# A change to a kernel

A Trainium2 kernel in raw Bass for eight cores. Each change is traced through the code before it is run; then its result is given, and at the end why.

## The inputs

From the reference program:

~~~python
kernel_name = 'mk_adj_preln_d1_adj_r2_00ff48'
_drawn_inputs = setup_inputs
def setup_inputs(seed: int=0):
    np.random.seed(seed)
    _w = jnp.asarray
    def _rec_inputs():
        import jax
        import jax.numpy as jnp
        _gk = jax.random.key(seed)
        x = 7.22e-05 + 1 * jax.random.normal(jax.random.fold_in(_gk, 1), (4096, 512), jnp.float32)
        _w = (1.0 + jnp.arange(4096, dtype=jnp.float32)) ** (-0.5)
        _w = _w / _w.mean()
        _pij = jnp.clip(0.00390625 * _w[:, None] * _w[None, :], 0.0, 1.0)
        _a = jax.random.uniform(jax.random.fold_in(_gk, 2), (4096, 4096)) < _pij
        _af = _a.astype(jnp.float32)
        adj = _af
        return (x, adj)
    x, adj = _rec_inputs()
    def _L0_gnn_setup():
        import jax, jax.numpy as jnp
        import numpy as np
        N = 4096
        D = 512
        key = jax.random.key(seed)
        ks = jax.random.split(key, 13)
        w_scale = 1.0 / np.sqrt(D)
        inp = {'query': jax.random.normal(ks[0], (N, D), dtype=jnp.float32), 'key': jax.random.normal(ks[1], (N, D), dtype=jnp.float32), 'value': jax.random.normal(ks[2], (N, D), dtype=jnp.float32), 'adj_matrix': jax.random.randint(ks[3], (N, N), 0, 2).astype(jnp.float32), 'Wq': jax.random.normal(ks[4], (D, D), dtype=jnp.float32) * w_scale, 'bq': jax.random.normal(ks[5], (D,), dtype=jnp.float32) * 0.01, 'Wk': jax.random.normal(ks[6], (D, D), dtype=jnp.float32) * w_scale, 'bk': jax.random.normal(ks[7], (D,), dtype=jnp.float32) * 0.01, 'Wv': jax.random.normal(ks[8], (D, D), dtype=jnp.float32) * w_scale, 'bv': jax.random.normal(ks[9], (D,), dtype=jnp.float32) * 0.01, 'Wm': jax.random.normal(ks[10], (D, D), dtype=jnp.float32) * w_scale, 'bm': jax.random.normal(ks[11], (D,), dtype=jnp.float32) * 0.01}
        return inp
    _L0_gnn_all = _L0_gnn_setup()
    _L0_gnn_in = {k: v for k, v in _L0_gnn_all.items() if k in ('key', 'value', 'Wq', 'bq', 'Wk', 'bk', 'Wv', 'bv', 'Wm', 'bm')}
    del _L0_gnn_all
    return {'x': x, 'adj': adj, 'L0_gnn_key': _L0_gnn_in['key'], 'L0_gnn_value': _L0_gnn_in['value'], 'L0_gnn_Wq': _L0_gnn_in['Wq'], 'L0_gnn_bq': _L0_gnn_in['bq'], 'L0_gnn_Wk': _L0_gnn_in['Wk'], 'L0_gnn_bk': _L0_gnn_in['bk'], 'L0_gnn_Wv': _L0_gnn_in['Wv'], 'L0_gnn_bv': _L0_gnn_in['bv'], 'L0_gnn_Wm': _L0_gnn_in['Wm'], 'L0_gnn_bm': _L0_gnn_in['bm']}
def setup_inputs(seed=0):
    import zlib
    import numpy as np
    out = dict(_drawn_inputs(seed))
    spreads = {}
    factors = {'L0_gnn_bq': 59.222, 'L0_gnn_bk': 64.0, 'L0_gnn_bv': 6.173, 'L0_gnn_bm': 5.768}
    for name, (base, spread) in spreads.items():
        noise = np.random.default_rng([zlib.crc32(name.encode()), seed]).standard_normal(out[name].shape)
        drawn = base * np.exp(spread * noise) if base else spread * noise
        out[name] = jnp.asarray(drawn.astype(out[name].dtype))
    for name, factor in factors.items():
        out[name] = (out[name] * factor).astype(out[name].dtype)
    return out
~~~

## The kernel

This version passes the check below. Parts that the changes do not touch are left out, as marked.

~~~python
from contextlib import ExitStack
import concourse.bass as bass
from concourse import mybir
ALU = mybir.AluOpType
ACT = mybir.ActivationFunctionType
F32 = mybir.dt.float32
F32R = mybir.dt.float32r
U32 = mybir.dt.uint32
AX = mybir.AxisListType
P = 128
CORES = 8
N = 4096
D = 512
ROWS = N // CORES
T = ROWS // P
KC = D // P
CHUNK = 512
C = N // CHUNK
SUBS = CHUNK // P
PAIRS = N // P // 2
FIRST = 10
ITEM = KC * CHUNK
HALF = ITEM // 2
WM, WV, WQ, WK = range(4)
UNSPLIT = 3
OPENING = 768
RAW = 4
SLOTS = 6
PARTS = ((0, 0), (0, 1), (1, 0))
PIECES = 2 * PAIRS
WEIGHT_SPLITS = [(i, k) for k in range(UNSPLIT, KC) for i in (WM, WV)] + [(i, k) for i in (WQ, WK) for k in range(KC)]
ORDER = {piece: n + 1 for n, piece in enumerate(WEIGHT_SPLITS)}
EPS = 1e-5
NORM_BY_DVE, NORM_BY_ACT = (0, 2), (1, 3)
STORES = [(t, slice(0, D)) for t in range(T - 1)] + [(T - 1, slice(n * D // 2, (n + 1) * D // 2)) for n in range(2)]
SCORE_DIV = float(N) ** 0.5
THRESHOLD = 1e-5 * SCORE_DIV
PENALTY = 1e9 * SCORE_DIV
STEEP = float(2.0 ** 71)
HIGHEST = 3.0e38
def build(nc, x, opening, opening_rest, weights, stream, adj_chunks, vecs_in, bm, out):
    with ExitStack() as ctx:
        sb = lambda name, shape, dt=F32: ctx.enter_context(nc.sbuf_tensor(name, shape, dt))
        sem = lambda name: ctx.enter_context(nc.semaphore(name))
        scores = sb("scores", [P, 2 * PAIRS, ROWS])
        raw = sb("raw", [P, RAW, HALF])
        parts = sb("parts", [P, SLOTS, 2, HALF], F32R)
        rows = sb("rows", [P, 2, T, CHUNK])
        hq = sb("hq", [P, KC, 2, ROWS], F32R)
        turned = sb("turned", [P, KC, 2, ROWS], F32R)
        m_parts = sb("m_parts", [P, KC, 2, D], F32R)
        lowest = sb("lowest", [P, 2, ROWS])
        sums = sb("sums", [P, 2, ROWS])
        row_bc = sb("row_bc", [P, ROWS])
        out_bias = sb("out_bias", [P, D])
        ident = sb("ident", [P, P])
        ones = sb("ones", [P, P])
        ones_hi = sb("ones_hi", [P, P], F32R)
        vecs = sb("vecs", [P, 3, KC])
        steep_bias = sb("steep_bias", [P, 1])
        bn = sb("bn", [P, T, 6])
        mean_var = sb("mean_var", [P, T, 2])
        rstd = sb("rstd", [P, T])
        newton = sb("newton", [P, T])
        std = sb("std", [P, T])
        eps_bias = sb("eps_bias", [P, 1])
        bq_bk = sb("bq_bk", [P, 1])
        bq_bk_parts = sb("bq_bk_parts", [P, KC])
        row_low = sb("row_low", [P, T])
        row_sum = sb("row_sum", [P, T])
        duo = [ctx.enter_context(nc.psum_tensor(f"duo{i}", [P, 2, 512], F32)) for i in range(2)]
        solo = [ctx.enter_context(nc.psum_tensor(f"solo{i}", [P, 512], F32)) for i in range(4)]
        head_in = [[sem(f"head_in{i}_{k}") for k in range(KC)] for i in range(4)]
        opening_in = [sem(f"opening_in{n}") for n in range(3)]
        x_in = [sem(f"x_in{t}") for t in range(T)]
        raw_in = [sem(f"raw_in{s}") for s in range(RAW)]
        adj_in = [sem(f"adj_in{s}") for s in range(2)]
        vecs_here, bm_here, x_again, stored = sem("vecs_here"), sem("bm_here"), sem("x_again"), sem("stored")
        weight_hi, weight_lo, piece_hi, piece_lo = sem("weight_hi"), sem("weight_lo"), sem("piece_hi"), sem("piece_lo")
        ident_zero, ident_ready, ones_ready, eps_ready, root_there, pool_set = (
            sem(s) for s in ("ident_zero", "ident_ready", "ones_ready", "eps_ready", "root_there", "pool_set"))
# ... lines 82 to 87 left out
        qk_ready, qk_hi, qk_lo = sem("qk_ready"), sem("qk_hi"), sem("qk_lo")
        c_parts, c_row, c_here = sem("c_parts"), sem("c_row"), sem("c_here")
        seeded, pair_ready, scored, abs_done, steep, masked, low_done = (
            sem(s) for s in ("seeded", "pair_ready", "scored", "abs_done", "steep", "masked", "low_done"))
        ones_split, bias_parts, bias_hi, bias_lo, bias_ready, bias_added, x_biased = (
            sem(s) for s in ("ones_split", "bias_parts", "bias_hi", "bias_lo", "bias_ready", "bias_added", "x_biased"))
        low_joined, low_turned, low_spread, low_bc = (
            sem(s) for s in ("low_joined", "low_turned", "low_spread", "low_bc"))
        shifted, exped, p_hi, p_lo, p_used, summed = (
            sem(s) for s in ("shifted", "exped", "p_hi", "p_lo", "p_used", "summed"))
        low_kept, low_gap, fade_ready, first_done, faded, sums_faded = (
            sem(s) for s in ("low_kept", "low_gap", "fade_ready", "first_done", "faded", "sums_faded"))
        sum_joined, sum_turned, sums_ready = sem("sum_joined"), sem("sum_turned"), sem("sums_ready")
        att_ready, att_hi, att_lo = sem("att_ready"), sem("att_hi"), sem("att_lo")
        out_ready, rows_out = sem("out_ready"), sem("rows_out")
        def bank(n):
            return duo[n // 2][:, n % 2, :] if n < 4 else solo[n - 4][:, :]
        ATT = (5, 6, 7, 0)
        OUT = (1, 2, 3, 4, 6)
        SUM_BANK = ATT[0]
        def raw_weight(i, k):
            return scores[:, PAIRS + (2 * k + i if i in (WM, WV) else 4 * i + k), :]
        first_slices = scores[:, PAIRS:PAIRS + 2, :].rearrange("p a b -> p (a b)")
        first_wm = first_slices[:, 0:OPENING].rearrange("p (h c) -> p h c", h=2)[:, :, 0:D // 2]
        def first_wv(d):
            at = d * OPENING // 2 + D // 2 if d < 2 else OPENING + (d - 2) * P
            return first_slices[:, at:at + P]
        def weight_part(i, part, k):
            slot, at = (0, i) if i in (WM, WV) else ((1 if i == WQ else 3) + k // 2, k % 2)
            return parts[:, slot, part, at * CHUNK:(at + 1) * CHUNK]
        def piece_part(s, part):
            return parts[:, (s + 5) % SLOTS, part, :]
        def weight_ready(eng, i, k):
            eng.wait_ge(weight_hi, ORDER[i, k])
            eng.wait_ge(weight_lo, ORDER[i, k])
        def piece_ready(eng, s):
            eng.wait_ge(piece_hi, s + 1)
            eng.wait_ge(piece_lo, s + 1)
        def bias_split(part):
            return turned[:, 0, part, :]
        def pair_of(g):
            return scores[:, 2 * g:2 * g + 2, :]
        def slot_of(g, part):
            home = hq if g // 2 % 2 else turned
            return home[:, 2 * g % KC:2 * g % KC + 2, part, :]
        def p_part(j, part):
            home = hq if j // 4 % 2 else turned
            return home[:, j % KC, part, :]
        def steep_of(g):
            if g < PAIRS - 3:
                return pair_of(g + 2)
            half = (g - (PAIRS - 3)) % 2
            return rows[:, 0, 2 * half:2 * half + 2, :]
        def both(ap):
            return ap.unsqueeze(1).broadcast_to([P, 2, ROWS])
        with nc.Block() as block:
            @block.sync
            def _(sp):
                def load_weight(i, k):
                    sp.dma_start(raw_weight(i, k), weights[bass.ts(KC * i + k, P), :]).then_inc(head_in[i][k], 16)
                def load_x(t):
                    sp.dma_start(rows[:, 0, t, :], x[bass.ts(t, P), :]).then_inc(x_in[t], 16)
                def load_piece(s):
                    if s >= RAW:
                        piece_ready(sp, s - RAW)
                    sp.dma_start(raw[:, s % RAW, :], stream[bass.ts(s, P), :]).then_inc(raw_in[s % RAW], 16)
                def load_adj(c):
                    if c == 0:
                        sp.wait_ge(normed, len(NORM_BY_DVE))
                        sp.wait_ge(normed_too, len(NORM_BY_ACT))
                    elif c == 1:
                        sp.wait_ge(h_turned, KC)
                    else:
                        sp.wait_ge(scored, 2 * (c - 1))
                    sp.dma_start(rows[:, c % 2, :, :].rearrange("p t m -> p (t m)"),
                                 adj_chunks[bass.ts(c, P), :]).then_inc(adj_in[c % 2], 16)
                for n in range(2):
                    sp.dma_start(first_slices[:, n * OPENING // 2:(n + 1) * OPENING // 2],
                                 opening[bass.ts(n, P), :]).then_inc(opening_in[n], 16)
                sp.dma_start(first_slices[:, OPENING:2 * D], opening_rest).then_inc(opening_in[2], 16)
                load_x(0)
                load_weight(WM, 1)
                load_weight(WV, 1)
                for t in range(1, T):
                    load_x(t)
                for k in range(2, KC):
                    load_weight(WM, k)
                    load_weight(WV, k)
                for i in (WQ, WK):
                    for k in range(KC):
                        load_weight(i, k)
                sp.dma_start(vecs[:, :, :].rearrange("p v k -> p (v k)"), vecs_in).then_inc(vecs_here, 16)
                load_piece(0)
                load_piece(1)
                load_adj(0)
                sp.dma_start(out_bias[:, :], bm.partition_broadcast(P)).then_inc(bm_here, 16)
                load_piece(2)
                load_piece(3)
                load_adj(1)
                for s in range(RAW, PIECES):
                    load_piece(s)
                    if s % 2 == 0 and 2 <= s // 2 - 2 < C:
                        load_adj(s // 2 - 2)
                sp.wait_ge(masked, PAIRS)
                sp.dma_start(rows[:, 0, :, :], x.rearrange("(t p) d -> p t d", p=P)).then_inc(x_again, 16)
                for n, (t, cut) in enumerate(STORES):
                    sp.wait_ge(rows_out, n + 1)
                    sp.dma_start(out[bass.ts(t, P), cut], rows[:, 1, t, cut]).then_inc(stored, 16)
                sp.wait_ge(stored, 16 * len(STORES))
            @block.tensor
            def _(pe):
                def three(to, w, m, start, stop, seeds=False):
                    for n, (a, b) in enumerate(PARTS):
                        last = nc.tensor.matmul(to, w(a), m(b), start=start and n == 0, stop=stop and n == len(PARTS) - 1,
                                                skip_group_check=seeds)
                    return last
                def m_product(k):
                    for d in range(KC):
                        cut = slice(d * P, (d + 1) * P)
                        if k == 0:
                            if d != 1:
                                pe.wait_ge(opening_in[min(d, 2)], 16)
                            for h in range(2):
                                if d == 0 and h == 1:
# ... lines 212 to 240 left out
                for k in range(KC):
# ... lines 242 to 244 left out
                    for o in range(KC):
# ... lines 246 to 249 left out
                        if k == KC - 1:
                            last.then_inc(q_ready, 1)
                for k in range(KC):
                    weight_ready(pe, WK, k)
                    pe.wait_ge(q_hi, k + 1)
                    pe.wait_ge(q_lo, k + 1)
                    if k == KC - 2:
                        pe.wait_ge(c_parts, 1)
                        pe.wait_ge(ones_ready, 1)
                        nc.tensor.matmul(bank(3), ones[:, :], row_bc[:, :], start=True, stop=True).then_inc(c_row, 1)
                    for e in range(KC):
                        if k == 0:
                            pe.wait_ge(m_lo, e + 1)
                        last = three(bank(4 + e), lambda a: weight_part(WK, a, k)[:, e * P:(e + 1) * P],
                                     lambda b: turned[:, k, b, :], k == 0, k == KC - 1)
                        if k == KC - 1:
                            last.then_inc(qk_ready, 1)
                def score_block(g, half):
                    for k in range(KC):
                        if g == 0 and half == 0:
                            pe.wait_ge(qk_hi, k + 1)
                            pe.wait_ge(qk_lo, k + 1)
                        at = k * 2 * P + half * P
                        last = three(duo[g % 2][:, half, :], lambda a: piece_part(g, a)[:, at:at + P],
                                     lambda b: hq[:, k, b, :], False, k == KC - 1, seeds=True)
                    return last
                def turn_low(n, to, low):
                    pe.wait_ge(low_joined, n)
                    for t in range(T):
                        last = nc.tensor.transpose(bank(to)[:, t * P:(t + 1) * P], low[:, t * P:(t + 1) * P], ident[:, :])
                    last.then_inc(low_turned, 1)
                def spread_low(n, to, spread):
                    pe.wait_ge(low_spread, n)
                    for t in range(T):
                        last = nc.tensor.transpose(bank(to)[:, t * P:(t + 1) * P], spread[:, t * P:(t + 1) * P], ident[:, :])
                    last.then_inc(low_bc, 1)
                for g in range(PAIRS):
                    piece_ready(pe, g)
                    pe.wait_ge(seeded, g + 1)
                    score_block(g, 0)
                    if g == 3:
                        pe.wait_ge(ones_split, 1)
                        pe.wait_ge(bias_hi, 1)
                        pe.wait_ge(bias_lo, 1)
                        nc.tensor.matmul(bank(5), ones_hi[:, :], bias_split(0), start=True, stop=False)
                        nc.tensor.matmul(bank(5), ones_hi[:, :], bias_split(1), start=False, stop=True).then_inc(bias_ready, 1)
                    if g == FIRST + 2:
                        spread_low(1, 4, scores[:, 2 * PAIRS - 1, :])
                    score_block(g, 1).then_inc(pair_ready, 1)
                    if g == FIRST + 1:
                        turn_low(1, 6, scores[:, 2 * PAIRS - 2, :])
                def block_times_values(j, d, start, stop, seeds):
                    at = j % 2 * D + d * P
                    return three(bank(ATT[d]), lambda a: piece_part(PAIRS + j // 2, a)[:, at:at + P],
                                 lambda b: p_part(j, b), start, stop, seeds)
                pe.wait_ge(scored, PAIRS - 1)
                pe.wait_ge(bias_added, 1)
                for g in range(PAIRS):
# ... lines 308 to 310 left out
                    if g in (FIRST - 1, PAIRS - 1):
                        for d in range(KC):
                            for h in range(2):
                                last = block_times_values(2 * g + h, d, False, h == 1, g >= FIRST)
                            last.then_inc(first_done if g == FIRST - 1 else att_ready, 1)
                        continue
                    for h in range(2):
                        for d in range(KC):
                            if g == FIRST and h == 0:
                                pe.wait_ge(faded, d + 1)
                            last = block_times_values(2 * g + h, d, g == 0 and h == 0, False, g >= FIRST)
                        if g == 6 and h == 1:
                            pe.wait_ge(scored, PAIRS)
                            turn_low(2, 2, scores[:, 0, :])
                        if g == 7 and h == 0:
                            spread_low(2, 1, scores[:, 1, :])
                    last.then_inc(p_used, 1)
                pe.wait_ge(shifted, PAIRS)
                for n, (t, cut) in enumerate(STORES):
                    for k in range(KC):
                        if n == 0:
                            pe.wait_ge(att_hi, k + 1)
                            pe.wait_ge(att_lo, k + 1)
                        last = three(bank(OUT[n])[:, cut], lambda a: turned[:, k, a, t * P:(t + 1) * P],
                                     lambda b: m_parts[:, k, b, cut], k == 0, k == KC - 1)
                    last.then_inc(out_ready, 1)
                    if n == 0:
                        pe.wait_ge(sum_joined, 1)
                        for t in range(T):
                            last = nc.tensor.transpose(bank(SUM_BANK)[:, t * P:(t + 1) * P], scores[:, 2, t * P:(t + 1) * P],
                                                       ident[:, :])
                        last.then_inc(sum_turned, 1)
            @block.scalar
            def _(act):
                def weight_to_hi(i, k):
                    act.wait_ge(head_in[i][k], 16)
                    nc.scalar.activation(weight_part(i, 0, k), raw_weight(i, k), ACT.Copy).then_inc(weight_hi, 1)
                def used_up(eng, g):
                    if g >= FIRST - 1:
                        eng.wait_ge(first_done, KC)
                    eng.wait_ge(p_used, g + 1 if g < FIRST - 1 else g)
                def piece_to_hi(s):
                    act.wait_ge(raw_in[s % RAW], 16 * (s // RAW + 1))
                    if s == 1:
                        act.wait_ge(m_ready, KC)
                    elif 2 <= s < 4:
                        act.wait_ge(q_ready, KC)
                    elif 4 <= s < 6:
                        act.wait_ge(qk_ready, KC)
                    elif 6 <= s < SLOTS + PAIRS:
                        act.wait_ge(pair_ready, s - SLOTS + 1)
                    elif s >= SLOTS + PAIRS:
                        used_up(act, s - SLOTS - PAIRS)
                    nc.scalar.activation(piece_part(s, 0), raw[:, s % RAW, :], ACT.Copy).then_inc(piece_hi, 1)
                def seed(g):
                    if g >= 2:
                        act.wait_ge(scored, g - 1)
                    nc.scalar.activation(duo[g % 2][:, :, :], both(row_bc[:, :]), ACT.Copy).then_inc(seeded, 1)
                def steepen(g):
                    act.wait_ge(scored, g + 1)
                    if g >= 2:
                        act.wait_ge(masked, g - 1)
                    nc.scalar.activation(steep_of(g), pair_of(g), ACT.Abs).then_inc(abs_done, 1)
                    act.wait_ge(abs_done, g + 1)
                    nc.scalar.activation(steep_of(g), steep_of(g), ACT.Relu, bias=steep_bias[:, :], scale=-STEEP).then_inc(steep, 1)
                def exp_pair(g):
                    act.wait_ge(shifted, g + 1)
                    nc.scalar.activation(pair_of(g), pair_of(g), ACT.Exp, scale=-1.0 / SCORE_DIV).then_inc(exped, 1)
                def prob_hi(g):
                    act.wait_ge(exped, g + 1)
                    if g == 0:
                        act.wait_ge(qk_ready, KC)
                    elif g == 2:
                        act.wait_ge(pair_ready, PAIRS)
                    if g >= 4:
                        used_up(act, g - 4)
                    nc.scalar.activation(slot_of(g, 0), pair_of(g), ACT.Copy).then_inc(p_hi, 1)
                act.wait_ge(eps_ready, 1)
                nc.scalar.activation(std[:, 0:1], eps_bias[:, :], ACT.Sqrt).then_inc(root_there, 1)
                act.wait_ge(ones_ready, 1)
                nc.scalar.activation(ones_hi[:, :], ones[:, :], ACT.Copy).then_inc(ones_split, 1)
                act.wait_ge(root_there, 1)
                act.wait_ge(var_ready, T)
                nc.scalar.activation(std[:, :], mean_var[:, :, 1], ACT.Sqrt, bias=eps_bias[:, :]).then_inc(std_ready, 1)
                act.wait_ge(rstd_ready, 1)
                for t in NORM_BY_ACT:
                    nc.scalar.activation(rows[:, 1, t, :], rows[:, 0, t, :], ACT.Identity, bias=newton[:, t:t + 1],
# ... lines 398 to 420 left out
                piece_to_hi(3)
                act.wait_ge(c_row, 1)
                nc.scalar.activation(row_bc[:, :], bank(3), ACT.Copy).then_inc(c_here, 1)
                act.wait_ge(c_here, 1)
                seed(0)
                seed(1)
                for e in range(KC):
                    act.wait_ge(qk_ready, e + 1)
                    nc.scalar.activation(hq[:, e, 0, :], bank(4 + e), ACT.Copy).then_inc(qk_hi, 1)
                act.wait_ge(pool_set, 1)
                for i in range(PAIRS):
                    if i >= 1:
                        if i + 1 < PAIRS:
                            seed(i + 1)
                    if i >= FIRST + 4:
                        prob_hi(i - FIRST - 4)
                    if i >= 1:
                        steepen(i - 1)
                    if i >= FIRST + 3:
                        exp_pair(i - FIRST - 3)
                    piece_to_hi(i + 4)
                    if i == 1:
                        act.wait_ge(qk_ready, KC)
                        act.wait_ge(bias_parts, 1)
                        nc.scalar.activation(bias_split(0), sums[:, 1, :], ACT.Copy).then_inc(bias_hi, 1)
                steepen(PAIRS - 1)
                for g in range(PAIRS):
                    if g + 2 < PAIRS:
                        prob_hi(g + 2)
                    if g == 7:
                        act.wait_ge(low_bc, 2)
                        act.wait_ge(seeded, PAIRS)
                        nc.scalar.activation(row_bc[:, :], bank(1), ACT.Copy).then_inc(low_kept, 1)
                    if g + 3 < PAIRS:
                        exp_pair(g + 3)
                    if PAIRS + g + 4 < PIECES:
                        piece_to_hi(PAIRS + g + 4)
                    if g == 8:
                        act.wait_ge(low_gap, 1)
                        nc.scalar.activation(row_bc[:, :], row_bc[:, :], ACT.Exp, scale=-1.0 / SCORE_DIV).then_inc(fade_ready, 1)
                for k in range(KC):
                    act.wait_ge(att_ready, k + 1)
                    nc.scalar.activation(turned[:, k, 0, :], bank(ATT[k]), ACT.Copy).then_inc(att_hi, 1)
            @block.vector
            def _(dve):
                steps = [0]
                def link(ins):
                    steps[0] += 1
                    ins.then_inc(dve_step, 1)
                    dve.wait_ge(dve_step, steps[0])
                def less_hi(to, lo_sem, x, dt_hi):
                    nc.vector.tensor_tensor(to, x, dt_hi.bitcast(F32), ALU.subtract).then_inc(lo_sem, 1)
                def weight_to_lo(i, k):
                    dve.wait_ge(weight_hi, ORDER[i, k])
                    less_hi(weight_part(i, 1, k), weight_lo, raw_weight(i, k), weight_part(i, 0, k))
                def piece_to_lo(s):
                    dve.wait_ge(piece_hi, s + 1)
                    less_hi(piece_part(s, 1), piece_lo, raw[:, s % RAW, :], piece_part(s, 0))
# ... lines 479 to 521 left out
                for o in range(1, KC):
                    last = nc.vector.scalar_tensor_tensor(out=row_bc[:, :], in0=bank(o), scalar=vecs[:, 1, o:o + 1],
                                                          in1=row_bc[:, :], op0=ALU.mult, op1=ALU.add)
                    if o < KC - 1:
                        link(last)
                last.then_inc(c_parts, 1)
                to = sums[:, 1, :]
                link(nc.vector.tensor_scalar(to.rearrange("p (h c) -> p h c", h=2), first_wm, vecs[:, 2, 0:1], None, ALU.mult))
                for k in range(1, KC):
                    last = nc.vector.scalar_tensor_tensor(out=to, in0=raw_weight(WM, k), scalar=vecs[:, 2, k:k + 1], in1=to,
                                                          op0=ALU.mult, op1=ALU.add)
                    if k < KC - 1:
                        link(last)
                last.then_inc(bias_parts, 1)
                piece_to_lo(1)
                for e in range(KC):
                    dve.wait_ge(qk_hi, e + 1)
                    less_hi(hq[:, e, 1, :], qk_lo, bank(4 + e), hq[:, e, 0, :])
                piece_to_lo(2)
                def with_adj(g):
                    c = g // 2
                    dve.wait_ge(pair_ready, g + 1)
                    dve.wait_ge(adj_in[c % 2], 16 * (c // 2 + 1))
                    if g == PAIRS - 1:
                        dve.wait_ge(low_bc, 1)
                    if 2 <= g < PAIRS - 1:
                        dve.wait_ge(masked, g - 1)
                    nc.vector.tensor_tensor(pair_of(g), duo[g % 2][:, :, :], rows[:, c % 2, 2 * (g % 2):2 * (g % 2) + 2, :],
                                            ALU.mult).then_inc(scored, 1)
                def mask(g):
                    dve.wait_ge(steep, g + 1)
                    nc.vector.scalar_tensor_tensor(out=pair_of(g), in0=steep_of(g), scalar=PENALTY, in1=pair_of(g),
                                                   op0=ALU.min, op1=ALU.subtract).then_inc(masked, 1)
                def lower(g):
                    dve.wait_ge(masked, g + 1)
                    if g:
                        dve.wait_ge(low_done, g)
                    else:
                        dve.wait_ge(pool_set, 1)
                    nc.vector.tensor_tensor(lowest[:, :, :], lowest[:, :, :], pair_of(g), ALU.min).then_inc(low_done, 1)
                def join_low(g, to):
                    dve.wait_ge(low_done, g + 1)
                    nc.vector.tensor_tensor(to, lowest[:, 0, :], lowest[:, 1, :], ALU.min).then_inc(low_joined, 1)
                def low_of_rows(n, frm, to):
                    dve.wait_ge(low_turned, n)
                    link(nc.vector.tensor_reduce(row_low[:, :], bank(frm).rearrange("p (t m) -> p t m", t=T), AX.X, ALU.min))
                    nc.vector.tensor_copy(to.rearrange("p (t m) -> p t m", t=T),
                                          row_low[:, :].unsqueeze(2).broadcast_to([P, T, P])).then_inc(low_spread, 1)
                def shift(g):
                    first = g < FIRST
                    dve.wait_ge(low_bc, 1 if first else 2)
                    if not first:
                        dve.wait_ge(low_kept, 1)
                    dve.wait_ge(masked, g + 1)
                    nc.vector.tensor_tensor(pair_of(g), pair_of(g), both(bank(4 if first else 1)), ALU.subtract).then_inc(shifted, 1)
                def prob_lo(g):
                    dve.wait_ge(p_hi, g + 1)
                    less_hi(slot_of(g, 1), p_lo, pair_of(g), slot_of(g, 0))
                def add_up(g):
                    dve.wait_ge(exped, g + 1)
                    if g == 1:
                        dve.wait_ge(bias_ready, 1)
                    else:
                        dve.wait_ge(summed, g - 1)
                    if g == FIRST:
                        dve.wait_ge(sums_faded, 1)
                    nc.vector.tensor_tensor(sums[:, :, :], pair_of(0) if g == 1 else sums[:, :, :], pair_of(g),
                                            ALU.add).then_inc(summed, 1)
                def fade_sums():
                    dve.wait_ge(fade_ready, 1)
                    dve.wait_ge(summed, FIRST - 1)
                    nc.vector.tensor_tensor(sums[:, :, :], sums[:, :, :], both(row_bc[:, :]), ALU.mult).then_inc(sums_faded, 1)
                def fade(d):
                    dve.wait_ge(fade_ready, 1)
                    dve.wait_ge(first_done, d + 1)
                    nc.vector.tensor_tensor(bank(ATT[d]), bank(ATT[d]), row_bc[:, :], ALU.mult).then_inc(faded, 1)
                def att_to_lo(k):
                    dve.wait_ge(att_hi, k + 1)
                    less_hi(turned[:, k, 1, :], att_lo, bank(ATT[k]), turned[:, k, 0, :])
                for i in range(PAIRS):
                    if i >= 1:
                        with_adj(i - 1)
                    if i == FIRST + 2:
                        low_of_rows(1, 6, scores[:, 2 * PAIRS - 1, :])
                    if i >= 2:
                        mask(i - 2)
                        if i - 2 < FIRST:
                            lower(i - 2)
                    if i >= FIRST + 4:
                        prob_lo(i - FIRST - 4)
                    if i == FIRST + 1:
                        join_low(FIRST - 1, scores[:, 2 * PAIRS - 2, :])
                    if i == 2:
                        dve.wait_ge(bias_hi, 1)
                        less_hi(bias_split(1), bias_lo, sums[:, 1, :], bias_split(0))
                    if i == 4:
                        dve.wait_ge(bias_ready, 1)
                        dve.wait_ge(bm_here, 16)
                        nc.vector.tensor_tensor(out_bias[:, :], bank(5), out_bias[:, :], ALU.add).then_inc(bias_added, 1)
                    if i >= FIRST + 2:
                        shift(i - FIRST - 2)
                    piece_to_lo(i + 3)
                with_adj(PAIRS - 1)
                mask(PAIRS - 2)
                prob_lo(2)
                shift(4)
                piece_to_lo(PAIRS + 3)
                mask(PAIRS - 1)
                shift(5)
                prob_lo(3)
                lower(FIRST)
                piece_to_lo(PAIRS + 4)
                for g in range(2, 5):
                    shift(g + 4)
                    prob_lo(g + 2)
                    lower(FIRST + g - 1)
                    piece_to_lo(PAIRS + g + 3)
                shift(9)
                prob_lo(7)
                lower(PAIRS - 2)
                piece_to_lo(PAIRS + 8)
                add_up(1)
                lower(PAIRS - 1)
                join_low(PAIRS - 1, scores[:, 0, :])
                prob_lo(8)
                piece_to_lo(PAIRS + 9)
                low_of_rows(2, 2, scores[:, 1, :])
                prob_lo(9)
                piece_to_lo(PAIRS + 10)
                shift(10)
                shift(11)
                nc.vector.tensor_tensor(row_bc[:, :], bank(4), row_bc[:, :], ALU.subtract).then_inc(low_gap, 1)
                prob_lo(10)
                shift(12)
                piece_to_lo(PAIRS + 11)
                add_up(2)
                prob_lo(11)
                shift(13)
                fade(0)
                piece_to_lo(PAIRS + 12)
                fade(1)
                fade(2)
                fade(3)
                prob_lo(12)
                shift(14)
                piece_to_lo(PAIRS + 13)
                add_up(3)
                prob_lo(13)
                shift(15)
                piece_to_lo(PAIRS + 14)
                add_up(4)
                add_up(5)
                prob_lo(14)
                piece_to_lo(PAIRS + 15)
                add_up(6)
                add_up(7)
# ... lines 678 to 701 left out
                    dve.wait_ge(out_ready, n + 1)
                    nc.vector.scalar_tensor_tensor(out=rows[:, 1, t, cut], in0=bank(OUT[n])[:, cut], scalar=row_sum[:, t:t + 1],
                                                   in1=rows[:, 0, t, cut], op0=ALU.mult, op1=ALU.add).then_inc(rows_out, 1)
            @block.gpsimd
            def _(pool):
                nc.gpsimd.memset(eps_bias[:, :], EPS).then_inc(eps_ready, 1)
                nc.gpsimd.memset(ones[:, :], 1.0).then_inc(ones_ready, 1)
                nc.gpsimd.memset(ident[:, :], 0.0).then_inc(ident_zero, 1)
                pool.wait_ge(ident_zero, 1)
                nc.gpsimd.affine_select(out=ident[:, :], in_=ident[:, :], compare_op=ALU.not_equal, fill=1.0,
                                        base=0, pattern=[[-1, P]], channel_multiplier=1).then_inc(ident_ready, 1)
                nc.gpsimd.memset(steep_bias[:, :], STEEP * THRESHOLD)
                nc.gpsimd.memset(lowest[:, :, :], HIGHEST).then_inc(pool_set, 1)
def kernel(x, adj, L0_gnn_key, L0_gnn_value, L0_gnn_Wq, L0_gnn_bq, L0_gnn_Wk, L0_gnn_bk, L0_gnn_Wv, L0_gnn_bv,
           L0_gnn_Wm, L0_gnn_bm):
# ... lines 717 to 738 left out
    args = [nc.dram_tensor(k, a.shape, mb.dt.from_np(a.dtype), kind="ExternalInput").ap() for k, a in in_maps[0].items()]
    args.append(nc.dram_tensor("out", (ROWS, D), mb.dt.from_np(np.dtype("float32")), kind="ExternalOutput").ap())
# ... lines 741 to 744 left out
~~~

## The check

Each version is built for the chip and then run in the instruction-level simulator with its race detector on. The run must end, and the outputs must be finite and agree with the reference within bounds. A version can fail by a data race, a semaphore race, a deadlock, NaN or inf, wrong values, a read of memory that it has not written, or a refusal by the build. The simulator fills memory that was never written with NaN and refuses most reads of bytes that still belong to an earlier tile.

## Change 1, to the kernel above

~~~diff
--- before.py
+++ after.py
@@ -39,6 +39,7 @@
 STEEP = float(2.0 ** 71)
 HIGHEST = 3.0e38
 def build(nc, x, opening, opening_rest, weights, stream, adj_chunks, vecs_in, bm, out):
+    low_line = nc.dram_tensor("low_line", (ROWS,), F32, kind="Internal").ap()
     with ExitStack() as ctx:
         sb = lambda name, shape, dt=F32: ctx.enter_context(nc.sbuf_tensor(name, shape, dt))
         sem = lambda name: ctx.enter_context(nc.semaphore(name))
@@ -52,6 +53,7 @@
         lowest = sb("lowest", [P, 2, ROWS])
         sums = sb("sums", [P, 2, ROWS])
         row_bc = sb("row_bc", [P, ROWS])
+        first_low = sb("first_low", [P, ROWS])
         out_bias = sb("out_bias", [P, D])
         ident = sb("ident", [P, P])
         ones = sb("ones", [P, P])
@@ -91,8 +93,8 @@
             sem(s) for s in ("seeded", "pair_ready", "scored", "abs_done", "steep", "masked", "low_done"))
         ones_split, bias_parts, bias_hi, bias_lo, bias_ready, bias_added, x_biased = (
             sem(s) for s in ("ones_split", "bias_parts", "bias_hi", "bias_lo", "bias_ready", "bias_added", "x_biased"))
-        low_joined, low_turned, low_spread, low_bc = (
-            sem(s) for s in ("low_joined", "low_turned", "low_spread", "low_bc"))
+        low_joined, low_turned, low_spread, low_bc, low_known, low_lined, low_here = (
+            sem(s) for s in ("low_joined", "low_turned", "low_spread", "low_bc", "low_known", "low_lined", "low_here"))
         shifted, exped, p_hi, p_lo, p_used, summed = (
             sem(s) for s in ("shifted", "exped", "p_hi", "p_lo", "p_used", "summed"))
         low_kept, low_gap, fade_ready, first_done, faded, sums_faded = (
@@ -138,6 +140,8 @@
                 return pair_of(g + 2)
             half = (g - (PAIRS - 3)) % 2
             return rows[:, 0, 2 * half:2 * half + 2, :]
+        def by_tiles(tile):
+            return tile[:, :].rearrange("p (m t) -> p t m", t=T)
         def both(ap):
             return ap.unsqueeze(1).broadcast_to([P, 2, ROWS])
         with nc.Block() as block:
@@ -188,6 +192,11 @@
                     load_piece(s)
                     if s % 2 == 0 and 2 <= s // 2 - 2 < C:
                         load_adj(s // 2 - 2)
+                    if s == FIRST + 8:
+                        sp.wait_ge(low_known, 1)
+                        sp.dma_start(low_line.rearrange("(p t) -> p t", t=T), row_low[:, :]).then_inc(low_lined, 16)
+                        sp.wait_ge(low_lined, 16)
+                        sp.dma_start(first_low[:, :], low_line.partition_broadcast(P)).then_inc(low_here, 16)
                 sp.wait_ge(masked, PAIRS)
                 sp.dma_start(rows[:, 0, :, :], x.rearrange("(t p) d -> p t d", p=P)).then_inc(x_again, 16)
                 for n, (t, cut) in enumerate(STORES):
@@ -278,8 +287,8 @@
                     for t in range(T):
                         last = nc.tensor.transpose(bank(to)[:, t * P:(t + 1) * P], low[:, t * P:(t + 1) * P], ident[:, :])
                     last.then_inc(low_turned, 1)
-                def spread_low(n, to, spread):
-                    pe.wait_ge(low_spread, n)
+                def spread_low(to, spread):
+                    pe.wait_ge(low_spread, 1)
                     for t in range(T):
                         last = nc.tensor.transpose(bank(to)[:, t * P:(t + 1) * P], spread[:, t * P:(t + 1) * P], ident[:, :])
                     last.then_inc(low_bc, 1)
@@ -293,8 +302,6 @@
                         pe.wait_ge(bias_lo, 1)
                         nc.tensor.matmul(bank(5), ones_hi[:, :], bias_split(0), start=True, stop=False)
                         nc.tensor.matmul(bank(5), ones_hi[:, :], bias_split(1), start=False, stop=True).then_inc(bias_ready, 1)
-                    if g == FIRST + 2:
-                        spread_low(1, 4, scores[:, 2 * PAIRS - 1, :])
                     score_block(g, 1).then_inc(pair_ready, 1)
                     if g == FIRST + 1:
                         turn_low(1, 6, scores[:, 2 * PAIRS - 2, :])
@@ -319,11 +326,11 @@
                             if g == FIRST and h == 0:
                                 pe.wait_ge(faded, d + 1)
                             last = block_times_values(2 * g + h, d, g == 0 and h == 0, False, g >= FIRST)
-                        if g == 6 and h == 1:
+                        if g == 7 and h == 0:
                             pe.wait_ge(scored, PAIRS)
                             turn_low(2, 2, scores[:, 0, :])
-                        if g == 7 and h == 0:
-                            spread_low(2, 1, scores[:, 1, :])
+                        if g == 7 and h == 1:
+                            spread_low(1, scores[:, 1, :])
                     last.then_inc(p_used, 1)
                 pe.wait_ge(shifted, PAIRS)
                 for n, (t, cut) in enumerate(STORES):
@@ -432,12 +439,12 @@
                     if i >= 1:
                         if i + 1 < PAIRS:
                             seed(i + 1)
-                    if i >= FIRST + 4:
-                        prob_hi(i - FIRST - 4)
+                    if i >= FIRST + 5:
+                        prob_hi(i - FIRST - 5)
                     if i >= 1:
                         steepen(i - 1)
-                    if i >= FIRST + 3:
-                        exp_pair(i - FIRST - 3)
+                    if i >= FIRST + 4:
+                        exp_pair(i - FIRST - 4)
                     piece_to_hi(i + 4)
                     if i == 1:
                         act.wait_ge(qk_ready, KC)
@@ -445,14 +452,14 @@
                         nc.scalar.activation(bias_split(0), sums[:, 1, :], ACT.Copy).then_inc(bias_hi, 1)
                 steepen(PAIRS - 1)
                 for g in range(PAIRS):
-                    if g + 2 < PAIRS:
-                        prob_hi(g + 2)
-                    if g == 7:
-                        act.wait_ge(low_bc, 2)
+                    if g == 8:
+                        act.wait_ge(low_bc, 1)
                         act.wait_ge(seeded, PAIRS)
                         nc.scalar.activation(row_bc[:, :], bank(1), ACT.Copy).then_inc(low_kept, 1)
-                    if g + 3 < PAIRS:
-                        exp_pair(g + 3)
+                    if g + 1 < PAIRS:
+                        prob_hi(g + 1)
+                    if g + 2 < PAIRS:
+                        exp_pair(g + 2)
                     if PAIRS + g + 4 < PIECES:
                         piece_to_hi(PAIRS + g + 4)
                     if g == 8:
@@ -542,8 +549,6 @@
                     c = g // 2
                     dve.wait_ge(pair_ready, g + 1)
                     dve.wait_ge(adj_in[c % 2], 16 * (c // 2 + 1))
-                    if g == PAIRS - 1:
-                        dve.wait_ge(low_bc, 1)
                     if 2 <= g < PAIRS - 1:
                         dve.wait_ge(masked, g - 1)
                     nc.vector.tensor_tensor(pair_of(g), duo[g % 2][:, :, :], rows[:, c % 2, 2 * (g % 2):2 * (g % 2) + 2, :],
@@ -562,18 +567,27 @@
                 def join_low(g, to):
                     dve.wait_ge(low_done, g + 1)
                     nc.vector.tensor_tensor(to, lowest[:, 0, :], lowest[:, 1, :], ALU.min).then_inc(low_joined, 1)
-                def low_of_rows(n, frm, to):
+                def low_of_rows(n, frm):
                     dve.wait_ge(low_turned, n)
-                    link(nc.vector.tensor_reduce(row_low[:, :], bank(frm).rearrange("p (t m) -> p t m", t=T), AX.X, ALU.min))
+                    if n == 2:
+                        dve.wait_ge(low_lined, 16)
+                    nc.vector.tensor_reduce(row_low[:, :], bank(frm).rearrange("p (t m) -> p t m", t=T), AX.X,
+                                            ALU.min).then_inc(low_known, 1)
+                def widen_low(to):
+                    dve.wait_ge(low_known, 2)
                     nc.vector.tensor_copy(to.rearrange("p (t m) -> p t m", t=T),
                                           row_low[:, :].unsqueeze(2).broadcast_to([P, T, P])).then_inc(low_spread, 1)
                 def shift(g):
-                    first = g < FIRST
-                    dve.wait_ge(low_bc, 1 if first else 2)
-                    if not first:
+                    dve.wait_ge(masked, g + 1)
+                    if g < FIRST:
+                        dve.wait_ge(low_here, 16)
+                        for half in range(2):
+                            block = scores[:, 2 * g + half, :].rearrange("p (t m) -> p t m", t=T)
+                            last = nc.vector.tensor_tensor(block, block, by_tiles(first_low), ALU.subtract)
+                    else:
                         dve.wait_ge(low_kept, 1)
-                    dve.wait_ge(masked, g + 1)
-                    nc.vector.tensor_tensor(pair_of(g), pair_of(g), both(bank(4 if first else 1)), ALU.subtract).then_inc(shifted, 1)
+                        last = nc.vector.tensor_tensor(pair_of(g), pair_of(g), both(bank(1)), ALU.subtract)
+                    last.then_inc(shifted, 1)
                 def prob_lo(g):
                     dve.wait_ge(p_hi, g + 1)
                     less_hi(slot_of(g, 1), p_lo, pair_of(g), slot_of(g, 0))
@@ -602,13 +616,13 @@
                     if i >= 1:
                         with_adj(i - 1)
                     if i == FIRST + 2:
-                        low_of_rows(1, 6, scores[:, 2 * PAIRS - 1, :])
+                        low_of_rows(1, 6)
                     if i >= 2:
                         mask(i - 2)
                         if i - 2 < FIRST:
                             lower(i - 2)
-                    if i >= FIRST + 4:
-                        prob_lo(i - FIRST - 4)
+                    if i >= FIRST + 5:
+                        prob_lo(i - FIRST - 5)
                     if i == FIRST + 1:
                         join_low(FIRST - 1, scores[:, 2 * PAIRS - 2, :])
                     if i == 2:
@@ -618,57 +632,56 @@
                         dve.wait_ge(bias_ready, 1)
                         dve.wait_ge(bm_here, 16)
                         nc.vector.tensor_tensor(out_bias[:, :], bank(5), out_bias[:, :], ALU.add).then_inc(bias_added, 1)
-                    if i >= FIRST + 2:
-                        shift(i - FIRST - 2)
+                    if i >= FIRST + 3:
+                        shift(i - FIRST - 3)
                     piece_to_lo(i + 3)
                 with_adj(PAIRS - 1)
+                prob_lo(1)
                 mask(PAIRS - 2)
+                shift(3)
+                piece_to_lo(PAIRS + 3)
                 prob_lo(2)
+                mask(PAIRS - 1)
                 shift(4)
-                piece_to_lo(PAIRS + 3)
-                mask(PAIRS - 1)
-                shift(5)
-                prob_lo(3)
                 lower(FIRST)
                 piece_to_lo(PAIRS + 4)
-                for g in range(2, 5):
-                    shift(g + 4)
-                    prob_lo(g + 2)
+                for g in range(2, 6):
+                    prob_lo(g + 1)
+                    shift(g + 3)
                     lower(FIRST + g - 1)
                     piece_to_lo(PAIRS + g + 3)
-                shift(9)
                 prob_lo(7)
-                lower(PAIRS - 2)
-                piece_to_lo(PAIRS + 8)
-                add_up(1)
                 lower(PAIRS - 1)
                 join_low(PAIRS - 1, scores[:, 0, :])
+                shift(9)
+                piece_to_lo(PAIRS + 9)
                 prob_lo(8)
-                piece_to_lo(PAIRS + 9)
-                low_of_rows(2, 2, scores[:, 1, :])
+                add_up(1)
+                low_of_rows(2, 2)
+                widen_low(scores[:, 1, :])
+                piece_to_lo(PAIRS + 10)
                 prob_lo(9)
-                piece_to_lo(PAIRS + 10)
                 shift(10)
+                dve.wait_ge(low_kept, 1)
+                nc.vector.tensor_tensor(row_bc[:, :].rearrange("p (t m) -> p t m", t=T), by_tiles(first_low),
+                                        row_bc[:, :].rearrange("p (t m) -> p t m", t=T), ALU.subtract).then_inc(low_gap, 1)
                 shift(11)
-                nc.vector.tensor_tensor(row_bc[:, :], bank(4), row_bc[:, :], ALU.subtract).then_inc(low_gap, 1)
+                piece_to_lo(PAIRS + 11)
                 prob_lo(10)
                 shift(12)
-                piece_to_lo(PAIRS + 11)
-                add_up(2)
+                for d in range(KC):
+                    fade(d)
+                piece_to_lo(PAIRS + 12)
                 prob_lo(11)
                 shift(13)
-                fade(0)
-                piece_to_lo(PAIRS + 12)
-                fade(1)
-                fade(2)
-                fade(3)
+                piece_to_lo(PAIRS + 13)
+                add_up(2)
                 prob_lo(12)
                 shift(14)
-                piece_to_lo(PAIRS + 13)
+                piece_to_lo(PAIRS + 14)
                 add_up(3)
                 prob_lo(13)
                 shift(15)
-                piece_to_lo(PAIRS + 14)
                 add_up(4)
                 add_up(5)
                 prob_lo(14)
~~~

### Trace

1. The hunks, in order.
- `low_line`: a new DRAM line of 512 floats.
- `first_low`: a new SBUF tile [128, 512] fp32.
- New semaphores `low_known`, `low_lined`, `low_here`.
- New view `by_tiles`.
- SP, after piece 18: `row_low` to DRAM, then a broadcast to `first_low`.
- PE: the first spread to bank 4 is removed; the second turn moves to g=7 h=0 and its spread to g=7 h=1.
- ACT: `prob_hi` and `exp_pair` are one trip later; `low_kept` is at g=8 before `prob_hi(9)`.
- DVE: the `low_bc` wait leaves `with_adj(15)`; `low_of_rows` is split with `widen_low`; `shift` below FIRST becomes two instructions reading `first_low`; the tail is reordered.

2. SBUF space per partition.
- `scores` 65536, `raw` 16384, `parts` 49152, `rows` 16384, `hq` 16384, `turned` 16384, `m_parts` 16384: 196608.
- `lowest` 4096, `sums` 4096, `row_bc` 2048, `first_low` 2048, `out_bias` 2048: 210944.
- `ident`, `ones`, `ones_hi`: 1536, giving 212480.
- The small tiles: vecs 48, bn 96, mean_var 32, three of 4 and six of 16, 284 bytes in all, or 480 if each is rounded up to 32.
- The total is 212764 or 212960. The Trainium skill's SBUF page gives 224 KiB active less 16 KiB of descriptor scratch, which is 212992. It fits, with as little as 32 bytes to spare.

3. Does the DRAM round trip keep the index? `row_low[p, t]` is the minimum of row t*128+p and goes to `low_line[4p+t]`. `by_tiles` reads [t, m] at column 4m+t, which is `row_low[m, t]`, the value of row t*128+m. The block view "p (t m)" puts that row at the same place. The mapping is right, and all operands of the new shift are in SBUF.

4. Is the trip ordered? `low_of_rows(1, 6)` increments `low_known` to 1 and SP waits for 1. The store raises `low_lined` to 16, SP waits for it, and only then issues the broadcast. The DMA page asks for exactly such a wait, since two DMAs are not ordered by their queue. `shift(0)` waits for `low_here` 16. The second reduce waits for `low_lined` 16 before it overwrites `row_low`, and `widen_low` waits for `low_known` 2. These close.

5. Can SP block the pipeline at s=18? `load_piece(18)` needs piece 14 split, which DVE does at i=11. `load_adj(7)` needs `scored` 12, from i=12. `low_known` 1 also comes at i=12, from the turn at PE g=11 and the join at i=11. DVE first needs `low_here` at i=13. `load_piece(19)` then needs piece 15, split at i=12. There is no cycle.

6. The removed `low_bc` wait at `with_adj(15)`, which writes scores[30] and scores[31]. Scores[31] is no longer a spread tile. Scores[30] is read by the first turn, and DVE waited for `low_turned` 1 inside `low_of_rows(1, 6)` at i=12. That covers it.

7. The loops by hand. ACT runs `exp_pair(0)` at i=14, `exp_pair(1)` and `prob_hi(0)` at i=15, then `prob_hi(1)`, `exp_pair(2)` at g=0. DVE runs `shift(0)`, `shift(1)`, `shift(2)` at i=13, 14, 15. It runs `prob_lo(0)` at i=15, then `with_adj(15)`, `prob_lo(1)`, `mask(14)`, `shift(3)`. Each `shift(g)` is issued before DVE waits for what depends on it. Pieces 19 through 30 are each split once in the printed tail, and lowers 10 through 15 all come before `shift(10)`.

8. Does the late part stall? DVE's `low_of_rows(2, 2)` needs PE g=7 h=0, whose probabilities need `prob_lo(7)`, already issued. `widen_low` lets PE g=7 h=1 spread to bank 1. ACT g=8 then copies it, raises `low_kept`, and does `prob_hi(9)`. DVE next does `prob_lo(9)`, `shift(10)` and the gap. `fade` needs `first_done` from PE g=9, which needs `prob_lo(9)` and piece 25, both earlier. PE lines 308 to 310 are left out. Nothing printed forms a cycle.

9. `shift` below FIRST signals only on its second half. The skill calls VectorE's queue strict FIFO, and the printed wait follows the second instruction, so the first half's subtraction is issued and executed ahead of it. The page does not spell out completion for that pair, so a small doubt remains, subordinate to what follows.

10. Who uses pair 0 when scores[0] is reused as scratch? The new tail reads:
`lower(PAIRS - 1)`, `join_low(PAIRS - 1, scores[:, 0, :])`, `shift(9)`, `piece_to_lo(PAIRS + 9)`, `prob_lo(8)`, `add_up(1)`.
The body of `add_up` takes `pair_of(0) if g == 1`, which is scores[0] and scores[1]. Before the change `add_up(1)` stood ahead of the join; now it stands behind it. So `add_up(1)` reads scores[0] after `join_low` has written the row minima there. Scores[1] is still intact, since `widen_low` comes after.

11. Is that read at least ordered behind the write? `join_low` increments `low_joined`, and DVE never waits for it directly. The waits between are `masked` 10 and `low_here` (shift 9), `piece_hi` 26, `p_hi` 9, `exped` 2 and `bias_ready` 1.
- `piece_hi` 26 comes from ACT at g=5, which needs `p_used` 4.
- `p_hi` 9 comes from ACT at g=7, which needs `exped` 9 and `p_used` 5.
- PE waits for `low_joined` 2 only inside the turn at g=7, after `p_used` 7.

None of these depends on the join. The vector-engine page says the DRAIN does not make a same-engine read-after-write safe and that such an edge needs a semaphore. It also measured that one intervening DVE op removes the stale read on the chip, and here four stand between. That makes the stale read unlikely on silicon but adds no ordering a race detector could follow. The kernel itself waits on its own semaphores for such edges (`summed`, `low_done`, `dve_step`).

12. What would the values be? With the join landed, `sums` gets minima in place of exp values for one 128-key block. With the sparse adjacency many minima are near PENALTY, 6.4e10, so row sums would be wrong but finite. Where `fade_sums` multiplies by about 1 the error survives. Wrong values would follow even if the race were tolerated.

13. Remaining places. Bank 4 is now free until `OUT[3]`. Bank 1 is read by the copy and by shifts 10 to 15, all before PE passes `shifted` 16. The gap waits for `low_kept` before rewriting `row_bc`. These hold.

14. Weighing. The certain fault is `add_up(1)` moved behind `join_low` into scores[0]. It shows first as an unordered write and read of the same SBUF bytes on VectorE during the run, and only at the end as wrong row sums. The forecast is a data race, with wrong values the runner-up.

Verdict before the run: it fails with a data race (chance of passing: 4 in 100).

### Result

The version was refused by the build.

~~~text
AssertionError: ran out of SBUF while allocating tensor bq_bk (dt.float32[128, 1]); need 4B, have 28B (base=229316, top=229344)
  line 754, in kernel: build(nc, *args)
  line 69, in build: bq_bk = sb("bq_bk", [P, 1])
  line 44, in <lambda>: sb = lambda name, shape, dt=F32: ctx.enter_context(nc.sbuf_tensor(name, shape, dt))
~~~

## Trying a fix

Allocating `bq_bk` needs 4 B while 28 B lie between base 229316 and top 229344. These fit starts aligned to 32: `eps_bias` occupies 229312 to 229316, so `bq_bk` would start at 229344, the top. `bq_bk_parts`, `row_low` and `row_sum` follow, so 128 B are missing. The 2048 B line `first_low = sb("first_low", [P, ROWS])` set it off; step 2 counted the padding but assumed a larger room. A repair must free 128 B while `first_low` stays live until the gap. Nine small tiles take 288 B padded but hold 27 floats, 108 B, hence one 128 B slot. Packing shares no bytes and changes no lifetimes. Step 10's slip is mended too: `add_up(1)` returns ahead of the join that overwrites `scores[:, 0, :]`.

~~~diff
--- before.py
+++ after.py
@@ -60,15 +60,10 @@
         ones_hi = sb("ones_hi", [P, P], F32R)
         vecs = sb("vecs", [P, 3, KC])
-        steep_bias = sb("steep_bias", [P, 1])
         bn = sb("bn", [P, T, 6])
         mean_var = sb("mean_var", [P, T, 2])
-        rstd = sb("rstd", [P, T])
-        newton = sb("newton", [P, T])
-        std = sb("std", [P, T])
-        eps_bias = sb("eps_bias", [P, 1])
-        bq_bk = sb("bq_bk", [P, 1])
-        bq_bk_parts = sb("bq_bk_parts", [P, KC])
-        row_low = sb("row_low", [P, T])
-        row_sum = sb("row_sum", [P, T])
+        small = sb("small", [P, 5 * T + KC + 3])
+        rstd, newton, std, row_low, row_sum = (small[:, n * T:(n + 1) * T] for n in range(5))
+        bq_bk_parts = small[:, 5 * T:5 * T + KC]
+        steep_bias, eps_bias, bq_bk = (small[:, 5 * T + KC + n:5 * T + KC + n + 1] for n in range(3))
         duo = [ctx.enter_context(nc.psum_tensor(f"duo{i}", [P, 2, 512], F32)) for i in range(2)]
         solo = [ctx.enter_context(nc.psum_tensor(f"solo{i}", [P, 512], F32)) for i in range(4)]
@@ -652,4 +647,5 @@
                     piece_to_lo(PAIRS + g + 3)
                 prob_lo(7)
+                add_up(1)
                 lower(PAIRS - 1)
                 join_low(PAIRS - 1, scores[:, 0, :])
@@ -657,5 +653,4 @@
                 piece_to_lo(PAIRS + 9)
                 prob_lo(8)
-                add_up(1)
                 low_of_rows(2, 2)
                 widen_low(scores[:, 1, :])
~~~

The packed tile starts at 229184 and ends at 229292, 52 B below the top, so allocation should finish. `add_up(1)` needs only `exped` 2 and `bias_ready` 1, both available before `prob_lo(7)` completes, so moving it adds no cycle. The nine names become slices, which all printed uses accept; left-out uses likely do. The remaining risk is a hidden ordering fault around the two-part shift or the DRAM trip, which the refusal kept from running. Chance of passing: 77 in 100.

The patched version passed the check.

The pass confirms that packing nine tiles into `small` cures the shortage for the check; it was not run on a chip. Nothing of the change is given up beyond the place of `add_up(1)`, whose move no run tested alone. "128 B are missing" is loose: under aligned starts `row_sum` would end 112 bytes past the top; 128 is the least saving needed in 32-byte steps, and the packing saves 160. That left-out uses accept slices was a guess.

## Why change 1 failed

The rule that decides: every SBUF tile, however small, takes room in 32-byte steps, and the whole list must end at or below the printed top. The steps are inferred from the message, which fits rounded starts and rounded sizes alike; the Trainium skill's SBUF page gives 224 KiB active, less 16 KiB of scratch. Before the change the list was 2048 bytes shorter, which left ample room.

On a chip. The build refuses this version, so no program exists and nothing reaches a chip.

The trace in hindsight. Step 2 went wrong. It reached 212960 correctly, compared it with 212992 and closed with "It fits, with as little as 32 bytes to spare". That assumed that nothing but the 16 KiB scratch is reserved. A margin of 32 bytes, which depends on the rounding of twelve small tiles, could not support a firm close and deserved to stand as a leading risk. The base and top in the message put at least 132 bytes more out of reach: 132 if sizes are rounded, 160 if starts are.

Steps 10 to 12 found a second fault, which no run shows: `join_low(PAIRS - 1, scores[:, 0, :])` ahead of `add_up(1)`, which reads `pair_of(0)`. The reading of the code holds; whether it would be reported as a race or as wrong values is not run. The patched version does not have it, since `add_up(1)` again precedes the join. Step 14 ranked this fault first, although a build refusal comes before any run.

To carry over. When a change adds an SBUF tile and the rounded sum comes within a few hundred bytes of the limit, treat a refusal as a leading outcome: in this build at least 132 bytes beyond the 16 KiB scratch were unavailable, and the message fits tiles placed in 32-byte steps.
